# A change to a kernel

A Trainium2 kernel in raw Bass. Each change is traced through the code before it is run; then its result is given, and at the end why.

## The kernel

This version passes the check below. Lines that stand in the diff are not repeated here, as marked.

~~~python
from contextlib import ExitStack
import concourse.bass as bass
from concourse import mybir
F32 = mybir.dt.float32
F32R = mybir.dt.float32r
I32 = mybir.dt.int32
ALU = mybir.AluOpType
ACTF = mybir.ActivationFunctionType
AX = mybir.AxisListType
def autoint(nc, X, table, WQ, WK, WV, WR, W1, b1, W2, b2, W3, b3, Wlin, out):
    BATCH, F = X.shape
    VOCAB = table.shape[0] // F
    D = table.shape[1]
    L = WQ.shape[0]
    H = 2
    DH = D // H
    N1, N2 = W1.shape[1], W2.shape[1]
    TB = 128
    TILES = BATCH // TB
    NP = TB // 2
    UP = 4
    C = UP * F
    UL = NP // UP
    NU = L * UL
    TOTAL = TILES * NU
    XC = NP * F
    FC = (F + 1) // 2
    LASTW = (F - 2 * (FC - 1)) * D
    BK = 4
    NB = FC // BK
    HF = H * F
    FOLDS = (F - 1).bit_length()
    KR = 64 + F
# ... lines 34 to 49 stand in the diff
        def sb(name, shape, dt=F32):
            return ctx.enter_context(nc.sbuf_tensor(name, shape, dt))
        def bank(name):
            return ctx.enter_context(nc.psum_tensor(name, [128, W], F32))
        def sem(name):
# ... lines 55 to 65 stand in the diff
        b2_b = sb("b2_b", [128, N2])
        w3_b = sb("w3_b", [128, N2])
        b3_b = sb("b3_b", [128, 1])
        wl_in = sb("wl_in", [F, 2, D])
        wl = sb("wl", [128, F])
        idx_in = sb("idx_in", [128, TILES, F], I32)
        f_off = sb("f_off", [128, F], I32)
        idx_t = sb("idx_t", [128, F], I32)
        emb = sb("emb", [128, F * D])
        embT = sb("embT", [128, 2, FC, TB])
# ... lines 76 to 91 stand in the diff
        h2w = sb("h2w", [128, N2])
        dnn = sb("dnn", [128, TILES])
        att_o = sb("att_o", [128, TILES])
# ... lines 95 to 108 stand in the diff
        pre_pool = sem("pre_pool")
        pre_dve = sem("pre_dve")
        pre_pe = sem("pre_pe")
        weights_ready = sem("weights_ready")
        idx_ready = sem("idx_ready")
        idx_copied = sem("idx_copied")
        gathered = sem("gathered")
        first_gathered = [sem(f"first_gathered{k}") for k in range(NB)]
        tr_ps = sem("tr_ps")
        embT_ready = sem("embT_ready")
        shuffled = sem("shuffled")
        l1_ps = sem("l1_ps")
        h1_ready = sem("h1_ready")
        h1T_ps = sem("h1T_ps")
        h1T_ready = sem("h1T_ready")
# ... lines 124 to 130 stand in the diff
        xh_ready = sem("xh_ready")
        xl_ready = sem("xl_ready")
        y_ps = sem("y_ps")
# ... lines 134 to 139 stand in the diff
        den_ready = sem("den_ready")
        rd_ready = sem("rd_ready")
        pn_ready = sem("pn_ready")
        t_ps = sem("t_ps")
        pt_ready = sem("pt_ready")
        o_ps = sem("o_ps")
        x_new = sem("x_new")
        fin_pe = sem("fin_pe")
        fin_dve = sem("fin_dve")
        fin_act = sem("fin_act")
        stored = sem("stored")
        LD_W = 16 * (2 + 2 * L + 2 * L + 2)
        LD_D = 16 * 7
        block = ctx.enter_context(nc.Block())
        def layer_of(u):
            return (u % NU) // UL
        def tile_step(s):
# ... lines 157 to 165 stand in the diff
        @block.sync
        def _(sp):
            sp.dma_start(idx_in[:], X.rearrange("(t p) f -> p t f", p=TB)).then_inc(ld_i, 16)
            sp.dma_start(w_in[:, 0:L, :], WQ.rearrange("l d c -> d l c")).then_inc(ld_w, 16)
            sp.dma_start(w_in[:, L:2 * L, :], WK.rearrange("l d c -> d l c")).then_inc(ld_w, 16)
            sp.wait_ge(pre_pool, 1)
# ... lines 172 to 179 stand in the diff
                         W1[0:(FC - 1) * 128, :].rearrange("(c p) n -> p c n", p=128)).then_inc(ld_d, 16)
            sp.dma_start(w1[0:LASTW, FC - 1, :], W1[(FC - 1) * 128:, :]).then_inc(ld_d, 16)
            sp.dma_start(w2[:], W2.rearrange("(c p) n -> p c n", p=128)).then_inc(ld_d, 16)
            sp.dma_start(b1_b[:], b1[None, :].to_broadcast([128, N1])).then_inc(ld_d, 16)
# ... lines 184 to 189 stand in the diff
        def shuffle(eng, t, k, e, odd):
            n = BK - 1 if odd and k == NB - 1 else BK
            src = embT[64 * odd:64 * odd + D, t % 2, k * BK:k * BK + n, NP * e:NP * (e + 1)]
            dst = xs[64 * e:64 * e + D, 0, :].rearrange("q (p f) -> q f p", f=F)
            f0 = 2 * BK * k + odd
# ... lines 195 to 201 stand in the diff
            nc.gpsimd.affine_select(out=ident[:], in_=ident[:], compare_op=ALU.not_equal, fill=1.0, base=0,
                                    pattern=[[-1, 128]], channel_multiplier=1).then_inc(pre_pool, 1)
            nc.gpsimd.memset(pn[:], 0.0).then_inc(pre_pool, 1)
            def gather(t):
                for f in range(F):
                    done = gathered if t else first_gathered[f // (2 * BK)]
                    nc.gpsimd.indirect_dma_start(
                        out=emb[:, f * D:(f + 1) * D], out_offset=None, in_=table,
                        in_offset=bass.IndirectOffsetOnAxis(ap=idx_t[:, f:f + 1], axis=0),
                    ).then_inc(done, 16)
            def gather_for(t):
                at_least(pool, tr_ps, t * NB)
                if t > 1:
                    pool.wait_ge(shuffled, t * NB * 4)
                nc.gpsimd.tensor_copy(idx_t[:], idx_in[:, t, :]).then_inc(idx_copied, 1)
                pool.wait_ge(idx_copied, t + 1)
                gather(t)
            def shuffle_for(t):
# ... lines 220 to 264 stand in the diff
                for h in range(H):
                    for e in range(2):
                        last = nc.tensor.matmul([Ob, Mb][h][64 * e:64 * e + D, l * D:(l + 1) * D],
                                                wT[DH * h:DH * (h + 1), L + l, :],
                                                wT[DH * h:DH * (h + 1), l, :], start=True, stop=True)
            last.then_inc(pre_pe, 1)
            pe.wait_ge(weights_ready, 1)
            pe.wait_ge(ld_d, LD_D)
            def embedding(t, k):
                for c in range(BK):
                    n = k * BK + c
                    w = LASTW if n == FC - 1 else 128
                    last = nc.tensor.transpose(Mb[0:w, c * 128:(c + 1) * 128], emb[:, n * 128:n * 128 + w], ident[:])
                last.then_inc(tr_ps, 1)
            def dense(t, s):
                if s < NB:
                    if t + 1 < TILES:
                        if s == 0:
                            pe.wait_ge(gathered, (t + 1) * 16 * F)
# ... lines 284 to 386 stand in the diff
                act.wait_ge(tr_ps, t * NB + k + 1)
                n = BK - 1 if k == NB - 1 else BK
                last = nc.scalar.copy(embT[:, t % 2, k * BK:k * BK + n, :].rearrange("q c b -> q (c b)"), Mb[:, 0:n * 128])
                if n < BK:
                    last = nc.scalar.copy(embT[0:LASTW, t % 2, k * BK + n, :], Mb[0:LASTW, n * 128:])
                last.then_inc(embT_ready, 1)
            def split_high(d):
                tile, at = divmod(d, NU // 2)
                if at < UL // 2:
                    act.wait_ge(shuffled, (tile + 1) * NB * 4)
                else:
                    act.wait_ge(x_new, d - UL // 2 + 1)
                at_least(act, o_ps, 2 * (d - XS) + 1)
                nc.scalar.copy(x_hi[:, d % XS, :],
                               xs[:, layer_of(2 * d), two_at(d):two_at(d) + 2 * C]).then_inc(xh_ready, 1)
            act.wait_ge(weights_ready, 1)
            for k in range(NB):
                evacuate_embedding(0, k)
# ... lines 405 to 438 stand in the diff
                    if ts < NB and t + 1 < TILES:
                        evacuate_embedding(t + 1, ts)
# ... lines 441 to 448 stand in the diff
                nc.vector.memset(SV[slot][:], 0.0)
            nc.vector.memset(ones_c[:], 1.0)
            dve.wait_ge(ld_i, 16)
            dve.wait_ge(pre_pool, 2)
# ... lines 453 to 478 stand in the diff
                nc.vector.tensor_tensor(x_lo[:, d % XS, :], xs[:, layer_of(2 * d), two_at(d):two_at(d) + 2 * C],
                                        x_hi[:, d % XS, :], ALU.subtract).then_inc(xl_ready, 1)
            for k in range(NB):
                dve.wait_ge(embT_ready, k + 1)
                for e in range(2):
                    for odd in range(2):
                        shuffle(nc.vector, 0, k, e, odd).then_inc(shuffled, 1)
            split_low(0)
            for s in range(STEPS):
                t, ts = tile_step(s)
# ... lines 489 to 537 stand in the diff
_INS = ["r_X", "L0_rec_emb_table", "L0_rec_WQ", "L0_rec_WK", "L0_rec_WV", "L0_rec_WR", "L0_rec_W1", "L0_rec_b1",
        "L0_rec_W2", "L0_rec_b2", "L0_rec_W3", "L0_rec_b3", "L0_rec_Wlin"]
def kernel(**inputs):
    import numpy as np
    import concourse.bacc as bacc
    from concourse.bass_utils import run_bass_kernel_spmd
    nc = bacc.Bacc("TRN2", target_bir_lowering=False, num_devices=1)
    arrays, args = {}, []
    for name in _INS:
        a = np.ascontiguousarray(inputs[name])
        arrays[name] = a
        args.append(nc.dram_tensor(name, a.shape, mybir.dt.from_np(a.dtype), kind="ExternalInput").ap())
    out = nc.dram_tensor("y", (inputs["r_X"].shape[0], 1), F32, kind="ExternalOutput").ap()
    autoint(nc, *args, out)
    r = run_bass_kernel_spmd(nc, [arrays], core_ids=[0])
    return r.results[0]["y"]
~~~

## The check

Each version is built for the chip and then run in the instruction-level simulator with its race detector on. The run must end, and the outputs must be finite and agree with the reference within bounds. A version can fail by a data race, a semaphore race, a deadlock, NaN or inf, wrong values, a read of memory that it has not written, or a refusal by the build. The simulator fills memory that was never written with NaN and refuses most reads of bytes that still belong to an earlier tile.

## Change 1, to the kernel above

~~~diff
--- before.py
+++ after.py
@@ -34,16 +34,21 @@
     W = 512
     KC = N1 // 128
     G = 4
-    SW = 256
-    YW = 2 * DH + 2 * HF
+    SR = 128
+    YR = F + DH
     YS = 4
-    VS = 5
+    VS = 6
     PS = 3
+    ES = 3
     XS = 5
-    SV_AT, EXP_AT, NORM_AT, PV_AT = 2, 3, 4, 6
+    XW = 4
+    SV_AT, EXP_AT, NORM_AT, T_AT, PV_AT = 2, 3, 4, 6, 7
     STEPS = TOTAL + PV_AT + 2
     L1_AT = NB
-    H1T_AT = L1_AT + 2 * FC
+    L1_STEPS = NU - 6 - L1_AT
+    L1_TWICE = 2 * FC - L1_STEPS
+    H1_AT = L1_AT + L1_STEPS
+    H1T_AT = H1_AT + 2
     L2_AT = H1T_AT + 1
     ctx = ExitStack()
     with ctx:
@@ -55,11 +60,8 @@
             return ctx.enter_context(nc.semaphore(name))
         ident = sb("ident", [128, 128])
         ones_c = sb("ones_c", [128, 1])
-        w_in = sb("w_in", [D, 2 * L, D])
-        wT = sb("wT", [D, 2 * L, D])
-        w_all = sb("w_all", [128, L, 4 * 128])
-        w_hi = sb("w_hi", [128, L, 3 * 128], F32R)
-        w_lo = sb("w_lo", [128, L, 3 * 128], F32R)
+        w_hi = sb("w_hi", [128, L, 2 * 128], F32R)
+        w_lo = sb("w_lo", [128, L, 2 * 128], F32R)
         w1 = sb("w1", [128, FC, N1])
         w2 = sb("w2", [128, KC, N2])
         b1_b = sb("b1_b", [128, N1])
@@ -76,16 +78,21 @@
         xs = sb("xs", [128, L + 1, XC])
         x_hi = sb("x_hi", [128, XS, 2 * C], F32R)
         x_lo = sb("x_lo", [128, XS, 2 * C], F32R)
-        yv = sb("yv", [128, L, YS, 2, YW])
-        v_sb = sb("v_sb", [KR, VS, G, 2, DH])
-        mx = sb("mx", [KR, 2, G, H])
-        sd = sb("sd", [KR, 2, G, H, F])
-        pe_sb = sb("pe_sb", [KR, 2, G, H, F])
-        den = sb("den", [KR, 2, G, H])
-        rd = sb("rd", [KR, 2, G, H])
-        pn = sb("pn", [KR, PS, G, H, 64])
+        xw = sb("xw", [128, XW, 2 * C])
+        w_all = xw[:].rearrange("q s c -> q (s c)")[:, 0:L * (2 * 128 + D)].rearrange("q (l c) -> q l c", l=L)
+        yv = sb("yv", [128, L, 2, YS, UP, YR])
+        v_sb = sb("v_sb", [KR, VS, 2, G, DH])
+        v_x = sb("v_x", [KR, VS, G, DH])
+        mx = sb("mx", [KR, 2, 2, G])
+        sd = sb("sd", [KR, 2, 2, G, F])
+        pe_sb = sb("pe_sb", [KR, ES, 2, G, F])
+        den = sb("den", [KR, 2, 2, G])
+        rd = sb("rd", [KR, 2, 2, G])
+        pn = sb("pn", [KR, PS, G, 2, 64])
         pt = sb("pt", [KR, 2, G, 2, F])
         red = sb("red", [128, TILES * NP])
+        w_in = red[0:D, 0:2 * L * D].rearrange("q (k d) -> q k d", d=D)
+        wT = red[0:D, 2 * L * D:4 * L * D].rearrange("q (k d) -> q k d", d=D)
         h1 = sb("h1", [128, N1])
         h1T = sb("h1T", [128, KC, 128])
         h2 = sb("h2", [128, N2])
@@ -95,14 +102,15 @@
         dnn_o = sb("dnn_o", [128, TILES])
         tot = sb("tot", [128, TILES])
         y_out = sb("y_out", [TILES, 128])
-        Yb, Tb, Ob, Mb = (bank(n) for n in ("Yb", "Tb", "Ob", "Mb"))
+        X0, X1, Ob, Mb = (bank(n) for n in ("X0", "X1", "Ob", "Mb"))
+        XB = [X0, X1]
         SV = [ctx.enter_context(nc.psum_tensor(n, [128, 2 * W], F32)) for n in ("SV0", "SV1")]
         def sv_scores(u):
-            return SV[u % 2][0:KR, :].rearrange("q (g w) -> q g w", w=SW)[:, :, DH:DH + HF].rearrange(
-                "q g (h f) -> q g h f", f=F)
+            return SV[u % 2][0:KR, :].rearrange("q (g w) -> q g w", w=SR)[:, :, 0:F]
         def sv_values(u):
-            return SV[u % 2][0:KR, :].rearrange("q (g w) -> q g w", w=SW)[:, :, 0:2 * (DH + HF)].rearrange(
-                "q g (b w) -> q g b w", w=DH + HF)[:, :, :, 0:DH]
+            return SV[u % 2][0:KR, :].rearrange("q (g w) -> q g w", w=SR)[:, :, F:F + DH]
+        def flat(tile, slot):
+            return tile[:, slot].rearrange("q r g f -> q (r g) f")
         ld_w = sem("ld_w")
         ld_i = sem("ld_i")
         ld_d = sem("ld_d")
@@ -124,7 +132,7 @@
         l2_ps = sem("l2_ps")
         h2_ready = sem("h2_ready")
         h2w_ready = sem("h2w_ready")
-        lin_free = sem("lin_free")
+        lin_step = sem("lin_step")
         red_done = sem("red_done")
         red_last = sem("red_last")
         dchain = sem("dchain")
@@ -134,6 +142,8 @@
         y_ready = sem("y_ready")
         sv_ps = sem("sv_ps")
         v_ready = sem("v_ready")
+        v_moved = [sem(f"v_moved{k}") for k in range(VS)]
+        exchanged = [sem(f"exchanged{k}") for k in range(XW)]
         mx_ready = sem("mx_ready")
         sd_ready = sem("sd_ready")
         e_ready = sem("e_ready")
@@ -157,9 +167,12 @@
             return s // NU, s % NU
         def two_at(d):
             return (d % (UL // 2)) * 2 * C
-        def x_pair(u, e, p):
-            at = (u % UL) * C + p * F
-            return xs[64 * e:64 * e + D, layer_of(u), at:at + F]
+        def x_pair(u, e, p, h):
+            if h == 0:
+                at = (u % UL) * C + p * F
+                return xs[64 * e:64 * e + D, layer_of(u), at:at + F]
+            at = (u % 2) * C + p * F
+            return xw[64 * (1 - e):64 * (1 - e) + D, (u // 2) % XW, at:at + F]
         def at_least(eng, semaphore, value):
             if value > 0:
                 eng.wait_ge(semaphore, value)
@@ -172,8 +185,8 @@
             for l in range(L):
                 for e in range(2):
                     lo = 64 * e
-                    sp.dma_start(w_all[lo:lo + D, l, 256 + lo:256 + lo + D], WR[l]).then_inc(ld_w, 16)
-                    sp.dma_start(w_all[lo:lo + D, l, 384:384 + D], WV[l]).then_inc(ld_w, 16)
+                    sp.dma_start(w_all[lo:lo + D, l, 128 + lo:128 + lo + D], WR[l]).then_inc(ld_w, 16)
+                    sp.dma_start(w_all[lo:lo + D, l, 256:256 + D], WV[l]).then_inc(ld_w, 16)
             for e in range(2):
                 sp.dma_start(wl_in[:, e, :], Wlin.rearrange("(f d) o -> f (d o)", f=F)).then_inc(ld_w, 16)
             sp.dma_start(w1[:, 0:FC - 1, :],
@@ -184,6 +197,28 @@
             sp.dma_start(b2_b[:], b2[None, :].to_broadcast([128, N2])).then_inc(ld_d, 16)
             sp.dma_start(w3_b[:], W3.rearrange("n o -> o n").to_broadcast([128, N2])).then_inc(ld_d, 16)
             sp.dma_start(b3_b[:], b3[None, :].to_broadcast([128, 1])).then_inc(ld_d, 16)
+            def exchange(d):
+                tile, at = divmod(d, NU // 2)
+                if at < UL // 2:
+                    sp.wait_ge(shuffled, (tile + 1) * NB * 4)
+                else:
+                    sp.wait_ge(x_new, d - UL // 2 + 1)
+                at_least(sp, sv_ps, 2 * (d - XW) + 2)
+                for e in range(2):
+                    lo, hi = 64 * e, 64 * (1 - e)
+                    sp.dma_start(xw[hi:hi + D, d % XW, :],
+                                 xs[lo:lo + D, layer_of(2 * d), two_at(d):two_at(d) + 2 * C]).then_inc(exchanged[d % XW], 16)
+            exchange(0)
+            for s in range(STEPS):
+                if s % 2 == 0 and s // 2 + 1 < TOTAL // 2:
+                    exchange(s // 2 + 1)
+                u = s - SV_AT
+                if 0 <= u < TOTAL:
+                    sp.wait_ge(v_ready, u + 1)
+                    for b in range(2):
+                        lo, hi = 64 * b, 64 * (1 - b)
+                        sp.dma_start(v_x[hi:hi + F, u % VS, :, :],
+                                     v_sb[lo:lo + F, u % VS, 1 - b, :, :]).then_inc(v_moved[u % VS], 16)
             sp.wait_ge(fin_act, 1)
             sp.dma_start(out.rearrange("(t p) o -> t (p o)", p=128), y_out[:]).then_inc(stored, 16)
             sp.wait_ge(stored, 16)
@@ -195,7 +230,7 @@
             return eng.tensor_copy(dst[:, f0:f0 + 2 * (n - 1) + 1:2, :], src)
         @block.gpsimd
         def _(pool):
-            nc.gpsimd.memset(w_all[:], 0.0).then_inc(pre_pool, 1)
+            nc.gpsimd.memset(w_all, 0.0).then_inc(pre_pool, 1)
             nc.gpsimd.iota(f_off[:], pattern=[[VOCAB, F]], base=0, channel_multiplier=0).then_inc(pre_pool, 1)
             nc.gpsimd.memset(ident[:], 0.0).then_inc(pre_pool, 1)
             pool.wait_ge(pre_pool, 3)
@@ -220,45 +255,50 @@
                 for k in range(NB):
                     pool.wait_ge(embT_ready, t * NB + k + 1)
                     if k == 0:
+                        at_least(pool, red_done, (t - 1) * (UL // 2))
                         pool.wait_ge(sv_ps, (t - 1) * NU + UL)
                         pool.wait_ge(xl_ready, (t - 1) * (NU // 2) + UL // 2)
                     for e in range(2):
                         for odd in range(2):
                             at_least(pool, shuffled, t * NB * 4 + k * 4 + e * 2 + odd)
                             shuffle(nc.gpsimd, t, k, e, odd).then_inc(shuffled, 1)
-            def lin(t):
-                pool.wait_ge(x_new, (t + 1) * (NU // 2))
-                prod = xs[:, L, :].rearrange("p (n f) -> p n f", f=F)
-                nc.gpsimd.tensor_tensor(prod, prod, wl[:, None, :].to_broadcast([128, NP, F]),
-                                        ALU.mult).then_inc(lin_free, 1)
-                pool.wait_ge(lin_free, t + 1)
-                n, done = F, 0
+            def lin(t, k):
+                n_steps = (t * (UL // 2) + k) * FOLDS
+                pool.wait_ge(x_new, t * (NU // 2) + (L - 1) * (UL // 2) + k + 1)
+                pool.wait_ge(shuffled, min(t + 2, TILES) * NB * 4)
+                at_least(pool, red_done, t * (UL // 2) + k)
+                prod = xs[:, L, k * 2 * C:(k + 1) * 2 * C].rearrange("p (n f) -> p n f", f=F)
+                nc.gpsimd.tensor_tensor(prod, prod, wl[:, None, :].to_broadcast([128, 2 * UP, F]),
+                                        ALU.mult).then_inc(lin_step, 1)
+                n, done = F, 1
                 while n > 1:
                     half = (n + 1) // 2
-                    dst = red[:, t * NP:(t + 1) * NP] if n == 2 else prod[:, :, 0:n - half]
+                    pool.wait_ge(lin_step, n_steps + done)
+                    at = t * NP + k * 2 * UP
+                    dst = red[:, at:at + 2 * UP] if n == 2 else prod[:, :, 0:n - half]
                     a, b = prod[:, :, 0:n - half], prod[:, :, half:n]
                     if n == 2:
                         a, b = a.rearrange("p n o -> p (n o)"), b.rearrange("p n o -> p (n o)")
-                    nc.gpsimd.tensor_tensor(dst, a, b, ALU.add).then_inc(red_done, 1)
+                    nc.gpsimd.tensor_tensor(dst, a, b, ALU.add).then_inc(red_done if n == 2 else lin_step, 1)
                     n, done = half, done + 1
-                    pool.wait_ge(red_done, t * FOLDS + done)
             pool.wait_ge(idx_ready, 1)
             gather_for(0)
             gather_for(1)
-            for t in range(TILES - 1):
-                if t:
-                    lin(t - 1)
-                shuffle_for(t + 1)
+            for t in range(TILES):
+                if t + 1 < TILES:
+                    shuffle_for(t + 1)
                 if t + 2 < TILES:
                     gather_for(t + 2)
-            lin(TILES - 2)
+                for k in range(UL // 2):
+                    if t < TILES - 1 or k < UL // 2 - 1:
+                        lin(t, k)
         @block.tensor
         def _(pe):
             pe.wait_ge(pre_pool, 5)
             pe.wait_ge(ld_w, LD_W)
             for k in range(2 * L):
-                nc.tensor.transpose(Yb[0:D, k * D:(k + 1) * D], w_in[:, k, :], ident[0:D, 0:D])
-            nc.tensor.transpose(Tb[0:128, 0:F], wl_in[:].rearrange("f e d -> f (e d)"),
+                nc.tensor.transpose(X0[0:D, k * D:(k + 1) * D], w_in[:, k, :], ident[0:D, 0:D])
+            nc.tensor.transpose(X1[0:128, 0:F], wl_in[:].rearrange("f e d -> f (e d)"),
                                 ident[0:F, 0:F]).then_inc(pre_pe, 1)
             pe.wait_ge(pre_dve, 1)
             for l in range(L):
@@ -284,103 +324,123 @@
                             at_least(pe, h2_ready, t)
                         pe.wait_ge(embT_ready, (t + 1) * NB + s)
                         embedding(t + 1, s)
-                elif s < H1T_AT:
-                    n, half = divmod(s - L1_AT, 2)
-                    if s == L1_AT:
+                elif s < H1_AT:
+                    i = s - L1_AT
+                    if i == 0:
                         if t + 1 < TILES:
                             pe.wait_ge(embT_ready, (t + 2) * NB)
                         at_least(pe, h2_ready, t)
-                    w = LASTW if n == FC - 1 else 128
-                    lo = half * (N1 // 2)
-                    last = nc.tensor.matmul(Mb[:, lo:lo + N1 // 2], embT[0:w, t % 2, n, :], w1[0:w, n, lo:lo + N1 // 2],
-                                            start=(n == 0 and half == 0), stop=(n == FC - 1), skip_group_check=True)
-                    if s == H1T_AT - 1:
+                    for k in ([2 * i, 2 * i + 1] if i < L1_TWICE else [i + L1_TWICE]):
+                        n, half = divmod(k, 2)
+                        w = LASTW if n == FC - 1 else 128
+                        lo = half * (N1 // 2)
+                        last = nc.tensor.matmul(Mb[:, lo:lo + N1 // 2], embT[0:w, t % 2, n, :],
+                                                w1[0:w, n, lo:lo + N1 // 2],
+                                                start=(n == 0 and half == 0), stop=(n == FC - 1), skip_group_check=True)
+                    if s == H1_AT - 1:
                         last.then_inc(l1_ps, 1)
                 elif s == H1T_AT:
                     pe.wait_ge(h1_ready, t + 1)
                     for c in range(KC):
                         last = nc.tensor.transpose(Mb[:, c * 128:(c + 1) * 128], h1[:, c * 128:(c + 1) * 128], ident[:])
                     last.then_inc(h1T_ps, 1)
-                elif s == L2_AT:
+                elif L2_AT <= s < L2_AT + 2:
                     pe.wait_ge(h1T_ready, t + 1)
-                    for c in range(KC):
+                    for c in range((s - L2_AT) * (KC // 2), (s - L2_AT + 1) * (KC // 2)):
                         last = nc.tensor.matmul(Mb[:, 0:N2], h1T[:, c, :], w2[:, c, :], start=(c == 0), stop=(c == KC - 1))
-                    last.then_inc(l2_ps, 1)
-            def product(out_ps, l, at, slot):
-                nc.tensor.matmul(out_ps, w_hi[:, l, at:at + 128], x_lo[:, slot, :], start=True, stop=False)
-                nc.tensor.matmul(out_ps, w_lo[:, l, at:at + 128], x_hi[:, slot, :], start=False, stop=False)
-                return nc.tensor.matmul(out_ps, w_hi[:, l, at:at + 128], x_hi[:, slot, :], start=False, stop=True)
+                    if s == L2_AT + 1:
+                        last.then_inc(l2_ps, 1)
+            def first_products(d):
+                l, slot = layer_of(2 * d), d % XS
+                for n, (w, x) in enumerate(((w_hi, x_lo), (w_lo, x_hi), (w_hi, x_hi))):
+                    for e in range(2):
+                        lo = 64 * e
+                        last = nc.tensor.matmul(XB[e][:, 0:2 * C], w[lo:lo + D, l, 0:128], x[lo:lo + D, slot, :],
+                                                start=(n == 0), stop=(n == 2))
+                last.then_inc(y_ps, 1)
+            def residual(d):
+                l, slot = layer_of(2 * d), d % XS
+                nc.tensor.matmul(Ob[:, 0:2 * C], w_hi[:, l, 128:256], x_lo[:, slot, :], start=True, stop=False)
+                nc.tensor.matmul(Ob[:, 0:2 * C], w_lo[:, l, 128:256], x_hi[:, slot, :], start=False, stop=False)
+                nc.tensor.matmul(Ob[:, 0:2 * C], w_hi[:, l, 128:256], x_hi[:, slot, :], start=False, stop=True)
             def scores(u):
-                l, slot = layer_of(u), u % YS
-                pe.wait_ge(y_ready, 2 * (u // 2) + 2)
+                l, slot, d = layer_of(u), u % YS, u // 2
+                pe.wait_ge(y_ready, 2 * d + 2)
+                pe.wait_ge(exchanged[d % XW], 32 * (d // XW + 1))
                 at_least(pe, sd_ready, u - 1)
-                for pp in range(2):
-                    rows = yv[:, l, slot, pp, :]
-                    for e, b in ((0, 0), (1, 1), (0, 1), (1, 0)):
-                        at = e * W + pp * SW + (DH if b else 0)
-                        cols = slice(b * (DH + HF), (b + 1) * (DH + HF))
-                        nc.tensor.matmul(SV[u % 2][64 * b:64 * b + F, at:at + DH + HF], x_pair(u, e, 2 * pp + b),
-                                         rows[64 * e:64 * e + D, cols], start=True, stop=True, skip_group_check=True)
-                for pp in range(2):
-                    for e, b in ((0, 1), (1, 0), (0, 0), (1, 1)):
-                        h = 1 - b
-                        at = e * W + pp * SW + b * (DH + HF)
-                        last = nc.tensor.matmul(SV[u % 2][64 * h:64 * h + F, at:at + DH], x_pair(u, e, 2 * pp + b),
-                                                w_all[64 * e:64 * e + D, l, 384 + DH * h:384 + DH * (h + 1)],
+                for p in range(UP):
+                    for e, h in ((0, 0), (0, 1), (1, 0), (1, 1)):
+                        r, b = e ^ h, p % 2
+                        at = r * W + (2 * e + p // 2) * SR
+                        last = nc.tensor.matmul(SV[u % 2][64 * b:64 * b + F, at:at + YR], x_pair(u, e, p, h),
+                                                yv[64 * r:64 * r + D, l, e, slot, p, :],
                                                 start=True, stop=True, skip_group_check=True)
                 last.then_inc(sv_ps, 1)
+            def transposes(u):
+                pe.wait_ge(pn_ready, u + 1)
+                at_least(pe, pt_ready, u - 1)
+                for g in range(G):
+                    last = nc.tensor.transpose(XB[u % 2][0:KR, g * 128:g * 128 + KR],
+                                               pn[:, u % PS, g, :, :].rearrange("q r f -> q (r f)")[:, 0:KR],
+                                               ident[0:KR, 0:KR])
+                last.then_inc(t_ps, 1)
+            def attended(u):
+                pe.wait_ge(pt_ready, u + 1)
+                pe.wait_ge(v_moved[u % VS], 32 * (u // VS + 1))
+                at = (u % 2) * C
+                for p in range(UP):
+                    for e in range(2):
+                        for h in range(H):
+                            r, b, g, po = e ^ h, p % 2, 2 * e + p // 2, 64 * e + DH * h
+                            v = v_sb[64 * r:64 * r + F, u % VS, r, g, :] if b == r else v_x[64 * r:64 * r + F, u % VS, g, :]
+                            last = nc.tensor.matmul(Ob[po:po + DH, at + p * F:at + (p + 1) * F], v,
+                                                    pt[64 * r:64 * r + F, u % 2, g, b, :],
+                                                    start=False, stop=True, skip_group_check=True)
+                last.then_inc(o_ps, 1)
             for k in range(NB):
                 pe.wait_ge(first_gathered[k], 16 * min(2 * BK, F - 2 * BK * k))
                 at_least(pe, embT_ready, k)
                 embedding(0, k)
             for s in range(STEPS):
                 t, ts = tile_step(s)
-                if s < TOTAL:
-                    d = s // 2
-                    if s % 2 == 0:
-                        pe.wait_ge(xl_ready, d + 1)
-                    at_least(pe, y_ready, s)
-                    product(Yb[:, 0:2 * C], layer_of(s), (s % 2) * 128, d % XS).then_inc(y_ps, 1)
-                u = s - PV_AT
-                if 0 <= u < TOTAL:
-                    pe.wait_ge(pn_ready, u + 1)
-                    at_least(pe, pt_ready, u)
-                    for g in range(G):
-                        last = nc.tensor.transpose(Tb[0:KR, g * 128:g * 128 + KR],
-                                                   pn[:, u % PS, g, :, :].rearrange("q h f -> q (h f)")[:, 0:KR],
-                                                   ident[0:KR, 0:KR])
-                    last.then_inc(t_ps, 1)
-                if s < TOTAL:
-                    dense(t, ts)
-                if 0 <= u < TOTAL and u % 2 == 0:
-                    at_least(pe, x_new, u // 2)
-                    product(Ob[:, 0:2 * C], layer_of(u), 256, (u // 2) % XS)
-                if 0 <= s - SV_AT < TOTAL:
-                    scores(s - SV_AT)
-                if 0 <= u < TOTAL:
-                    pe.wait_ge(pt_ready, u + 1)
-                    pe.wait_ge(v_ready, u + 1)
-                    at = (u % 2) * C
-                    for p in range(UP):
-                        for e in range(2):
-                            g = 2 * e + p // 2
-                            for h in range(H):
-                                po = 64 * e + DH * h
-                                last = nc.tensor.matmul(Ob[po:po + DH, at + p * F:at + (p + 1) * F],
-                                                        v_sb[64 * h:64 * h + F, u % VS, g, p % 2, :],
-                                                        pt[64 * h:64 * h + F, u % 2, g, p % 2, :],
-                                                        start=False, stop=True, skip_group_check=True)
-                    last.then_inc(o_ps, 1)
-            pe.wait_ge(red_done, (TILES - 1) * FOLDS)
+                tu, u = s - T_AT, s - PV_AT
+                if s % 2 == 0:
+                    if s < TOTAL:
+                        pe.wait_ge(xl_ready, s // 2 + 1)
+                        at_least(pe, pt_ready, s - T_AT)
+                        first_products(s // 2)
+                    if 0 <= u < TOTAL:
+                        attended(u)
+                    if s < TOTAL:
+                        dense(t, ts)
+                    if 0 <= s - SV_AT < TOTAL:
+                        scores(s - SV_AT)
+                    if 0 <= tu < TOTAL:
+                        pe.wait_ge(y_ready, min(s + 1, TOTAL))
+                        transposes(tu)
+                else:
+                    if 0 <= u < TOTAL:
+                        at_least(pe, x_new, u // 2)
+                        residual(u // 2)
+                    if s < TOTAL:
+                        dense(t, ts)
+                    if 0 <= tu < TOTAL:
+                        pe.wait_ge(y_ready, min(s + 1, TOTAL))
+                        transposes(tu)
+                    if 0 <= s - SV_AT < TOTAL:
+                        scores(s - SV_AT)
+                    if 0 <= u < TOTAL:
+                        attended(u)
+            pe.wait_ge(red_done, TILES * (UL // 2) - 1)
             pe.wait_ge(red_last, 1)
             for t in range(TILES):
                 for e in range(2):
                     lo = 64 * e
-                    last = nc.tensor.matmul(Yb[lo:lo + NP, t:t + 1], red[lo:lo + D, t * NP:(t + 1) * NP],
+                    last = nc.tensor.matmul(X0[lo:lo + NP, t:t + 1], red[lo:lo + D, t * NP:(t + 1) * NP],
                                             ones_c[lo:lo + D, :], start=True, stop=True)
             last.then_inc(fin_pe, 1)
             pe.wait_ge(fin_dve, 2)
-            nc.tensor.transpose(Tb[0:TILES, 0:128], tot[:], ident[:]).then_inc(fin_pe, 1)
+            nc.tensor.transpose(X1[0:TILES, 0:128], tot[:], ident[:]).then_inc(fin_pe, 1)
         @block.scalar
         def _(act):
             def evacuate_embedding(t, k):
@@ -405,34 +465,28 @@
             split_high(0)
             for s in range(STEPS):
                 t, ts = tile_step(s)
-                u = s - PV_AT - 1
+                if s % 2 == 0 and s < TOTAL:
+                    l, slot = layer_of(s), s % YS
+                    act.wait_ge(y_ps, s // 2 + 1)
+                    at_least(act, sv_ps, s - 2)
+                    for e in range(2):
+                        nc.scalar.copy(yv[:, l, e, slot:slot + 2, :, 0:F].rearrange("q u p f -> q (u p) f"),
+                                       XB[e][:, 0:2 * C].rearrange("q (n f) -> q n f", f=F)).then_inc(y_ready, 1)
+                u = s - PV_AT
                 if 0 <= u < TOTAL and u % 2 == 1:
                     d = u // 2
                     act.wait_ge(o_ps, u + 1)
                     if layer_of(u) == L - 1:
-                        at_least(act, red_done, (u // NU) * FOLDS)
+                        at_least(act, red_done, (u // NU - 1) * (UL // 2) + d % (UL // 2) + 1)
                     nc.scalar.activation(xs[:, layer_of(u) + 1, two_at(d):two_at(d) + 2 * C], Ob[:, 0:2 * C],
                                          ACTF.Relu).then_inc(x_new, 1)
                 u = s - EXP_AT
                 if 0 <= u < TOTAL:
                     act.wait_ge(sd_ready, u + 1)
-                    at_least(act, pn_ready, u - 1)
-                    nc.scalar.activation(pe_sb[:, u % 2, :, :, :].rearrange("q g h f -> q (g h f)"),
-                                         sd[:, u % 2, :, :, :].rearrange("q g h f -> q (g h f)"),
+                    at_least(act, pn_ready, u - ES + 1)
+                    nc.scalar.activation(pe_sb[:, u % ES].rearrange("q r g f -> q (r g f)"),
+                                         sd[:, u % 2].rearrange("q r g f -> q (r g f)"),
                                          ACTF.Exp).then_inc(e_ready, 1)
-                u = s - PV_AT
-                if 0 <= u < TOTAL:
-                    act.wait_ge(t_ps, u + 1)
-                    at_least(act, o_ps, u - 1)
-                    nc.scalar.copy(pt[:, u % 2, :, :, :].rearrange("q g a f -> q (g a) f"),
-                                   Tb[0:KR, :].rearrange("q (n f) -> q n f", f=64)[:, :, 0:F]).then_inc(pt_ready, 1)
-                if s < TOTAL:
-                    slot, l, h = (s - s % 2) % YS, layer_of(s), s % 2
-                    act.wait_ge(y_ps, s + 1)
-                    at_least(act, sv_ps, 2 * (s // 2) - 2)
-                    y = yv[:, l, slot:slot + 2, :, DH:DH + 2 * HF].rearrange("q u a (b c) -> q (u a) b c", c=HF)
-                    nc.scalar.copy(y[:, :, :, h * F:(h + 1) * F],
-                                   Yb[:, 0:2 * C].rearrange("q (n b f) -> q n b f", b=2, f=F)).then_inc(y_ready, 1)
                 if s % 2 == 0 and s // 2 + 1 < TOTAL // 2:
                     split_high(s // 2 + 1)
                 if s < TOTAL:
@@ -441,8 +495,14 @@
                     if ts == H1T_AT:
                         act.wait_ge(h1T_ps, t + 1)
                         nc.scalar.activation(h1T[:].rearrange("q k b -> q (k b)"), Mb[:], ACTF.Relu).then_inc(h1T_ready, 1)
+                u = s - T_AT
+                if 0 <= u < TOTAL:
+                    act.wait_ge(t_ps, u + 1)
+                    at_least(act, o_ps, u - 1)
+                    nc.scalar.copy(pt[:, u % 2, :, :, :].rearrange("q g a f -> q (g a) f"),
+                                   XB[u % 2][0:KR, :].rearrange("q (n f) -> q n f", f=64)[:, :, 0:F]).then_inc(pt_ready, 1)
             act.wait_ge(fin_pe, 2)
-            nc.scalar.activation(y_out[:], Tb[0:TILES, 0:128], ACTF.Sigmoid).then_inc(fin_act, 1)
+            nc.scalar.activation(y_out[:], X1[0:TILES, 0:128], ACTF.Sigmoid).then_inc(fin_act, 1)
         @block.vector
         def _(dve):
             for slot in range(2):
@@ -453,26 +513,27 @@
             nc.vector.tensor_tensor(idx_in[:], idx_in[:],
                                     f_off[:, None, :].to_broadcast([128, TILES, F]), ALU.add).then_inc(idx_ready, 1)
             dve.wait_ge(pre_pe, 1)
-            nc.vector.tensor_copy(wl[:], Tb[:, 0:F])
-            nc.vector.tensor_copy(wT[:].rearrange("q k d -> q (k d)"), Yb[0:D, 0:2 * L * D]).then_inc(pre_dve, 1)
+            nc.vector.tensor_copy(wl[:], X1[:, 0:F])
+            nc.vector.tensor_copy(red[0:D, 2 * L * D:4 * L * D], X0[0:D, 0:2 * L * D]).then_inc(pre_dve, 1)
             for l in range(L):
-                for h in range(H):
-                    at = 0 if h == 0 else YW - DH
-                    nc.vector.tensor_copy(
-                        yv[:, l, :, :, at:at + DH].rearrange("q s a c -> q (s a) c"),
-                        w_all[:, l:l + 1, 384 + DH * h:384 + DH * (h + 1)].to_broadcast([128, 2 * YS, DH]))
+                for e in range(2):
+                    for r in range(2):
+                        lo, h = 64 * r, e ^ r
+                        nc.vector.tensor_copy(
+                            yv[lo:lo + D, l, e, :, :, F:YR].rearrange("q s p c -> q (s p) c"),
+                            w_all[lo:lo + D, l:l + 1, 256 + DH * h:256 + DH * (h + 1)].to_broadcast([D, YS * UP, DH]))
             dve.wait_ge(pre_pe, 2)
             for e in range(2):
                 lo = 64 * e
                 for h in range(H):
                     last = nc.vector.tensor_copy(
-                        w_all[lo:lo + D, :, h * 128 + lo:h * 128 + lo + D],
+                        w_all[lo:lo + D, :, 64 * (e ^ h):64 * (e ^ h) + D],
                         [Ob, Mb][h][lo:lo + D, 0:L * D].rearrange("q (l d) -> q l d", l=L))
             last.then_inc(dchain, 1)
             dve.wait_ge(dchain, 1)
-            nc.vector.tensor_copy(w_hi[:], w_all[:, :, 0:384]).then_inc(dchain, 1)
+            nc.vector.tensor_copy(w_hi[:], w_all[:, :, 0:256]).then_inc(dchain, 1)
             dve.wait_ge(dchain, 2)
-            nc.vector.tensor_tensor(w_lo[:], w_all[:, :, 0:384], w_hi[:], ALU.subtract).then_inc(weights_ready, 1)
+            nc.vector.tensor_tensor(w_lo[:], w_all[:, :, 0:256], w_hi[:], ALU.subtract).then_inc(weights_ready, 1)
             dve.wait_ge(ld_d, LD_D)
             def split_low(d):
                 dve.wait_ge(xh_ready, d + 1)
@@ -489,49 +550,52 @@
                 u, v = s - NORM_AT, s - SV_AT
                 if 0 <= u < TOTAL:
                     dve.wait_ge(e_ready, u + 1)
-                    nc.vector.tensor_reduce(den[:, u % 2, :, :], pe_sb[:, u % 2, :, :, :], AX.X, ALU.add).then_inc(den_ready, 1)
+                    nc.vector.tensor_reduce(den[:, u % 2].rearrange("q r g -> q (r g)"), flat(pe_sb, u % ES),
+                                            AX.X, ALU.add).then_inc(den_ready, 1)
                 if s % 2 == 1 and (s + 1) // 2 < TOTAL // 2:
                     split_low((s + 1) // 2)
                 if 0 <= v < TOTAL:
                     dve.wait_ge(sv_ps, v + 1)
-                    nc.vector.tensor_reduce(mx[:, v % 2, :, :], sv_scores(v), AX.X, ALU.max).then_inc(mx_ready, 1)
+                    nc.vector.tensor_reduce(mx[:, v % 2].rearrange("q r g -> q (r g)"), sv_scores(v),
+                                            AX.X, ALU.max).then_inc(mx_ready, 1)
                     at_least(dve, o_ps, v - VS + 1)
-                    nc.vector.tensor_copy(v_sb[:, v % VS, :, :, :], sv_values(v)).then_inc(v_ready, 1)
+                    nc.vector.tensor_copy(flat(v_sb, v % VS), sv_values(v)).then_inc(v_ready, 1)
                 if 0 <= u < TOTAL:
                     dve.wait_ge(den_ready, u + 1)
-                    nc.vector.reciprocal(rd[:, u % 2, :, :], den[:, u % 2, :, :]).then_inc(rd_ready, 1)
+                    nc.vector.reciprocal(rd[:, u % 2], den[:, u % 2]).then_inc(rd_ready, 1)
                 if 0 <= v < TOTAL:
                     dve.wait_ge(mx_ready, v + 1)
                     at_least(dve, e_ready, v - 1)
-                    nc.vector.tensor_tensor(sd[:, v % 2, :, :, :], sv_scores(v),
-                                            mx[:, v % 2, :, :, None].to_broadcast([KR, G, H, F]),
+                    nc.vector.tensor_tensor(flat(sd, v % 2), sv_scores(v),
+                                            mx[:, v % 2].rearrange("q r g -> q (r g)")[:, :, None].to_broadcast([KR, 2 * G, F]),
                                             ALU.subtract).then_inc(sd_ready, 1)
                 if 0 <= u < TOTAL:
                     dve.wait_ge(rd_ready, u + 1)
                     at_least(dve, t_ps, u - PS + 1)
-                    nc.vector.tensor_tensor(pn[:, u % PS, :, :, 0:F], pe_sb[:, u % 2, :, :, :],
-                                            rd[:, u % 2, :, :, None].to_broadcast([KR, G, H, F]),
+                    nc.vector.tensor_tensor(pn[:, u % PS, :, :, 0:F].rearrange("q g r f -> q r g f"), pe_sb[:, u % ES],
+                                            rd[:, u % 2, :, :, None].to_broadcast([KR, 2, G, F]),
                                             ALU.mult).then_inc(pn_ready, 1)
                 if s < TOTAL:
-                    if ts == H1T_AT - 1:
+                    if ts == H1_AT:
                         dve.wait_ge(l1_ps, t + 1)
                         nc.vector.tensor_tensor(h1[:], Mb[:], b1_b[:], ALU.add).then_inc(h1_ready, 1)
-                    if ts == L2_AT:
+                    if ts == L2_AT + 1:
                         dve.wait_ge(l2_ps, t + 1)
                         nc.vector.tensor_tensor(h2[:], Mb[:, 0:N2], b2_b[:], ALU.add).then_inc(h2_ready, 1)
+                    if ts == L2_AT + 2:
                         dve.wait_ge(h2_ready, t + 1)
                         nc.vector.scalar_tensor_tensor(out=h2w[:], in0=h2[:], scalar=0.0, in1=w3_b[:],
                                                        op0=ALU.max, op1=ALU.mult).then_inc(h2w_ready, 1)
-                        dve.wait_ge(h2w_ready, t + 1)
-                        nc.vector.tensor_reduce(dnn[:, t:t + 1], h2w[:], AX.X, ALU.add)
+                if ts == 0 and 0 < t <= TILES:
+                    dve.wait_ge(h2w_ready, t)
+                    nc.vector.tensor_reduce(dnn[:, t - 1:t], h2w[:], AX.X, ALU.add)
             dve.wait_ge(x_new, TOTAL // 2)
-            dve.wait_ge(red_done, (TILES - 1) * FOLDS)
-            prod = xs[:, L, :].rearrange("p (n f) -> p n f", f=F)
-            nc.vector.tensor_tensor(prod, prod, wl[:, None, :].to_broadcast([128, NP, F]), ALU.mult).then_inc(dchain, 1)
+            prod = xs[:, L, XC - 2 * C:].rearrange("p (n f) -> p n f", f=F)
+            nc.vector.tensor_tensor(prod, prod, wl[:, None, :].to_broadcast([128, 2 * UP, F]), ALU.mult).then_inc(dchain, 1)
             dve.wait_ge(dchain, 3)
-            nc.vector.tensor_reduce(red[:, (TILES - 1) * NP:], prod, AX.X, ALU.add).then_inc(red_last, 1)
+            nc.vector.tensor_reduce(red[:, TILES * NP - 2 * UP:], prod, AX.X, ALU.add).then_inc(red_last, 1)
             dve.wait_ge(fin_pe, 1)
-            nc.vector.tensor_scalar(att_o[:], Yb[:, 0:TILES], 0.0, None, ALU.max)
+            nc.vector.tensor_scalar(att_o[:], X0[:, 0:TILES], 0.0, None, ALU.max)
             nc.vector.tensor_scalar(dnn_o[:], dnn[:], b3_b[:, 0:1], 0.0, ALU.add, ALU.max).then_inc(fin_dve, 1)
             dve.wait_ge(fin_dve, 1)
             nc.vector.tensor_tensor(tot[:], att_o[:], dnn_o[:], ALU.add).then_inc(fin_dve, 1)
~~~

### Trace

1. Hunks in order.
 - Constants: `SR=128`, `YR=F+DH`, `VS=6`, `ES=3`, `XW=4`, `T_AT=6`, `PV_AT=7`; layer 1 is spread over `L1_STEPS`.
 - Buffers: `w_all` becomes a view of `xw`, `w_in`/`wT` views of `red`; `v_x` is new; `yv`, `v_sb`, `mx`, `sd`, `pe_sb`, `den`, `rd`, `pn` change layout.
 - PSUM: `Yb`/`Tb` become `X0`/`X1`, still four single banks plus two doubles.
 - Semaphores: `lin_step`, `v_moved[6]`, `exchanged[4]`.
 - SP gains `exchange` and the value move. GpSimd runs `lin` per pair of units.
 - PE gets `first_products`, `residual`, `scores`, `transposes`, `attended`. ACT and DVE are reordered and reindexed.

2. Numbers. F, D and L are not printed. The code implies D=64 (two fields per 128 rows), and NB=FC/4 suggests F=39, FC=20, NB=5. With L=3: UL=16, NU=48, C=156, 2C=312, YR=71, KR=103. These serve as the trial values.

3. Does the `w_all` view fit, and is it dead before `exchange(0)`? L*(256+64)=960 ≤ 4*312=1248. DVE is its last reader, for `w_lo`, which increments `weights_ready`. ACT waits `weights_ready` before any `embT_ready`, and the DVE shuffles wait for that. `exchange(0)` waits `shuffled` ≥ 20, so a semaphore chain covers all slots.

4. The `red` views need 4*L*D=768 columns, so TILES ≥ 12; the batch is not shown. Their PE reads precede `pre_pe`, and the first `lin` write needs `x_new`, far later.

5. Head and half mapping. `w_all[..., 64*(e^h)]` puts head h=e^r in output rows 64r of `XB[e]`. `yv[64r, l, e]` gets these scores and V of the same h. `x_pair` gives rows 64e for h=0, and rows 64(1-e) from `xw` for h=1; both equal 64r. `exchange` moves rows `lo` to `hi`, which matches.

6. Do `scores` let two row tiles meet in one bank? `at = r*W + (2*e + p//2)*SR`: row tile r writes only bank r, ending at 3*128+71=455. `first_products` likewise uses bank `XB[e]` for row tile e. `attended` writes Ob from both row tiles, but (e,h) fixes the quadrant 64e+32h and its r, so no bank × quadrant has two row tiles. The Trainium skill reports collisions for one bank × quadrant, and also quotes a vendor warning per bank; the removed lines had the same split.

7. Values. `v_sb[64b+f, r, g]` is used directly when b==r. Otherwise SP copies `v_sb[lo.., 1-b]` to `v_x[hi..]`, so rows 64r hold r=1-b. `pn[64b+q, g, r, k]` transposes to `pt[64r+k, g, b, q]`, which is what `attended` reads. `pn` columns F..63 stay zero from the memset, and KR=103 covers two blocks.

8. May `first_products(1)` overwrite X0 before ACT copied d=0? At s=2, `at_least(pe, pt_ready, -4)` is skipped. PE waits `xl_ready` ≥ 2, that needs `xh_ready` ≥ 2, and ACT issues `split_high(1)` after the two `y_ready` copies of s=0. ACT is strict FIFO, so the copies come first. For s ≥ 7, `pt_ready` ≥ s-6 covers transposes through unit s-7.

9. May `transposes` overwrite unread products? Even s: tu is even, X0, wait `y_ready` ≥ s+1, which is the e=0 copy of this pair. Odd s: X1, wait s+1, which is both. After the end `min(s+1, TOTAL)` is all. The bank under each copy is never the one written.

10. Accumulation in Ob. Odd s: u=s-7 is even, `residual` starts the group after `x_new` ≥ u//2, then `attended(u)`. The next even s adds the odd unit, ACT waits `o_ps` u+1 and evacuates. No other start lands in Ob between.

11. Slot reuse.
 - `yv`: writing units s,s+1 waits `sv_ps` ≥ s-2, so units s-4,s-3 are read.
 - `xw`: `sv_ps` ≥ 2(d-4)+2, both units.
 - `v_sb`: `o_ps` ≥ v-5; attended(v-6) waited `v_moved`, so the DMA read is over too.
 - `v_x`: SP waits `v_ready` u+1, downstream of that.
 - `pe_sb`: `pn_ready` ≥ u-2 frees u-3.
 - `x_hi`: `o_ps` ≥ 2(d-5)+1 follows `residual(d-5)` on PE.

12. Semaphore mixing. Each `exchanged` and `v_moved` use adds 32 and PE waits the full 32*(n+1). The next increments cannot be issued before PE passed that wait, by step 11. An intermediate count therefore meets no wait.

13. Is there a cycle? At s=20 PE `first_products(10)` needs `pt_ready` 14, from ACT's step 19. ACT at 20 needs `sv_ps` 18 (PE step 19), then `o_ps` 14 (`attended(13)`, PE step 20, whose inputs come earlier). `split_high(11)` needs `o_ps` 13 and `x_new` 4. DVE at 20 needs `o_ps` 13 (PE 19). SP's `exchange(11)` needs `x_new` 4 and `sv_ps` 16. All point backwards. At a tile boundary `shuffled` depends on GpSimd, whose `shuffle_for(t+1)` precedes `lin(t,k)`, and it needs only early units.

14. `lin`: the multiply and five folds add 6 to `lin_step` = FOLDS for F=39; the sixth fold adds `red_done`. Each fold waits its predecessor. ACT waits (t-1)*8+k+1 before rewriting layer L. The total is TILES*8-1, as PE waits; the last pair goes to DVE with `dchain` 3.

15. `shuffle_for` rewrites layer 0 while exchange DMAs read it? `sv_ps` ≥ (t-1)*NU+UL implies those scores waited `exchanged`. That closes it.

16. Dense: L1_STEPS=37, L1_TWICE=3, so 6+34=40 matmuls. H1_AT=42, H1T_AT=44, L2 at 45 and 46, `h2w` at 47, the reduce at the next ts=0, including t=TILES. `Mb` is rewritten only after `h2_ready`.

17. Space: `yv`, `xw`, `v_x`, `v_sb`, `pe_sb` add about 16.5 kB; the removed weights give back about 12.3 kB. The net is near +4.2 kB; the total cannot be formed without the batch, and trial values leave it somewhat under 208 KiB. Operands keep at most three free dims; f32r pairs with f32r; GpSimd stays off PSUM.

18. No fault follows from the printed lines. The riskiest new access is sharing X0/X1 between products and transposes, closed by `pe.wait_ge(y_ready, min(s + 1, TOTAL))` and `at_least(pe, pt_ready, s - T_AT)`. The remaining doubt is SBUF space and unseen sizes. The forecast is a pass.

Verdict before the run: it passes the check (chance of passing: 83 in 100).

### Result

The version passed the check. It also gave the right result on a Trainium2 chip.

## Why change 1 passed

A near version failed with a data race:

~~~text
RaceCondition: Serialization hazard (Pool instruction with Q7 core 0 reading SBUF partitions 64-79 then Pool instruction with Q7 core 4 reading SBUF partitions 64-79): the earlier instruction is Pool instruction #1734 and engine Pool is only synchronized with Pool instructions through #1733 when the current instruction issues; two Q7 cores both reading, or both writing, the same 16 SBUF partitions at the same time can corrupt data and hang the Pool engine (seen on trn2 hardware). Make the Pool engine wait for the earlier instruction's completion before it issues the current one.
Earlier instruction:
[cut]
~~~

From that version to this one:

~~~diff
--- before.py
+++ after.py
@@ -256,4 +256,5 @@
                     pool.wait_ge(embT_ready, t * NB + k + 1)
                     if k == 0:
+                        at_least(pool, red_done, (t - 1) * (UL // 2))
                         pool.wait_ge(sv_ps, (t - 1) * NU + UL)
                         pool.wait_ge(xl_ready, (t - 1) * (NU // 2) + UL // 2)
@@ -265,4 +266,6 @@
                 n_steps = (t * (UL // 2) + k) * FOLDS
                 pool.wait_ge(x_new, t * (NU // 2) + (L - 1) * (UL // 2) + k + 1)
+                pool.wait_ge(shuffled, min(t + 2, TILES) * NB * 4)
+                at_least(pool, red_done, t * (UL // 2) + k)
                 prod = xs[:, L, k * 2 * C:(k + 1) * 2 * C].rearrange("p (n f) -> p n f", f=F)
                 nc.gpsimd.tensor_tensor(prod, prod, wl[:, None, :].to_broadcast([128, 2 * UP, F]),
~~~

The riskiest place is GpSimd's order: `shuffle_for(t + 1)` and then `lin(t, 0)`. An odd shuffle reads `embT[64 * odd:64 * odd + D, ...]`, so with `odd` = 1 core 0 reads partitions 64-79. The `lin` multiply covers 128 partitions from 0, so core 4 reads 64-79. Two cores both reading, or both writing, the same 16 partitions need a completion wait; this rule comes from the message. The Trainium skill says that consecutive Pool instructions are no barrier between cores, and asks for a wait where one reads partitions that a different core wrote; it does not give the case of two reads.

Here `pool.wait_ge(shuffled, min(t + 2, TILES) * NB * 4)` supplies that wait. The near version lacked it; its message has core 0 first and core 4 second, and the only pair in the printed Pool code that fits is the last odd shuffle and the first `lin` multiply. Where `t + 2 < TILES`, `gather_for(t + 2)` already waits for the same count, which leaves `t` = TILES - 2.

The earlier kernel was protected: `lin(t)` waited for the tile's last `x_new`, and ACT had already waited on `shuffled` in `split_high` for the next tile. The new `lin` starts after the first pair of the last layer, so that protection was lost.

`at_least(pool, red_done, (t - 1) * (UL // 2))` also orders the reverse pair, fold and then shuffle, where the first shuffle starts at partition 0 as the fold does and each later one waits on `shuffled`; removing it alone is not run. The version also ran correctly on the chip.

The trace in hindsight. The forecast was right. No step that decides the forecast is false. Two are worded wrongly: step 5 calls the first products in `yv` scores, which `scores` forms only later, and the last sentence of step 16 holds only from one tile to the next, since within a tile `Mb` is rewritten after `embT_ready`, `h1_ready` and `h1T_ready`. Recounting with the trial values confirms 6 `lin_step` increments per `lin`, 40 layer-1 matmuls, a column end of 455 in each `SV` bank and about +4.2 kB.

Step 18 puts the main risk in the sharing of X0/X1 (steps 8 and 9); the fault on which the near version failed was not reached. Step 13 notes that `shuffle_for(t+1)` precedes `lin(t,k)` and uses this only against a cycle; step 14 checks the folds. Neither mentions the `shuffled` wait in `lin` or compares start partitions.

Steps 2, 4 and 17 rest on unprinted sizes. The result settles the space doubt and the fit of the `red` views.

To carry over. When a GpSimd step is moved earlier by weakening its wait, compare the start partitions of neighbouring Pool instructions: one starting at 64 and one starting at 0 that reaches past partition 63, both read or both written, put different cores on the same partitions and need a completion wait or an explicit drain between them.
